# A change to a kernel

A Trainium2 kernel in raw Bass. Each change is traced through the code before it is run; then its result is given, and at the end why.

## The inputs

The reference program's inputs, by name, type and shape:

~~~text
x: float32 [128, 128, 64]
adj: float32 [128, 128, 128]
nodemask: float32 [128, 128]
L0_gnn_W1: float32 [128, 192]
L0_gnn_b1: float32 [192]
L0_gnn_W2: float32 [192, 64]
L0_gnn_b2: float32 [64]
L1_gnn_W0: float32 [64, 128]
L1_gnn_b0: float32 [128]
L1_gnn_W1: float32 [128, 128]
L1_gnn_b1: float32 [128]
L1_gnn_W2: float32 [128, 128]
L1_gnn_b2: float32 [128]
L1_gnn_Wout: float32 [128, 64]
L1_gnn_bout: float32 [64]
L2_gnn_weight: float32 [64, 64]
L2_gnn_bias: float32 [64]
L2_gnn_gamma: float32 [64]
L2_gnn_beta: float32 [64]
L3_gnn_t: float32 []
L3_gnn_W1: float32 [128, 64]
L3_gnn_b1: float32 [64]
L3_gnn_W2: float32 [64, 64]
L3_gnn_b2: float32 [64]
L3_gnn_E1: float32 [128, 64]
L3_gnn_be1: float32 [64]
L3_gnn_E2: float32 [64, 1]
L3_gnn_be2: float32 [1]
~~~

## The kernel

This version passes the check below. Parts that the changes do not touch are left out, as marked.

~~~python
import concourse.bass as bass
from concourse import mybir
from contextlib import ExitStack
F32 = mybir.dt.float32
F16 = mybir.dt.float16
I32 = mybir.dt.int32
ALU = mybir.AluOpType
ACT = mybir.ActivationFunctionType
AX = mybir.AxisListType
def gnn_stack_kernel(nc, a, out):
    B, N, F = a["x"].shape
    H = a["L0_gnn_W2"].shape[0]
    D1 = a["L1_gnn_W0"].shape[1]
    GS = 4
    NG = B // GS
    NI = NG // 2
    SC = 4
    EPS = 1e-5
    KEY = 257.0
    XC = 512
    NXC = B * F // XC
    GX = XC // F
    ctx = ExitStack()
    with ctx:
        def sb(name, shape, dt=F32):
            return ctx.enter_context(nc.sbuf_tensor(name, shape, dt))
        def sem(name):
            return ctx.enter_context(nc.semaphore(name))
        x = sb("x_all", [N, B * F])
        adjT = sb("adjT_all", [N, B * N])
        ident = sb("ident", [N, N])
        ident16 = sb("ident16", [N, N], F16)
        rankw = sb("rankw", [N, N], F16)
        ones16 = sb("ones16", [N, N], F16)
        ones = sb("ones", [N, N])
        key_i = sb("key_i", [N, N // SC + 1], I32)
        slot_key = sb("slot_key", [N, N // SC + 1])
        eps_col = sb("eps_col", [N, 1])
        w1a = sb("w1a", [F, H])
        w1b = sb("w1b", [F, H])
# ... lines 41 to 73 left out
        sgn = sb("sgn", [N, GS * N], F16)
        mask = sb("mask", [N, 2, GS * N], F16)
        rs = sb("rs", [N, 2, GS, SC, N], F16)
        onehot = sb("onehot", [N, (N // SC) * SC * N], F16)
        y = onehot[:, :].bitcast(F32)
        maxdeg = sb("maxdeg", [1, GS])
        maxdeg_i = sb("maxdeg_i", [1, GS], I32)
        chunks = sb("chunks", [1, B], I32)
        neg_slots = sb("neg_slots", [1, GS], F16)
        neg_pad = sb("neg_pad", [N, 2, GS])
        h0 = sb("h0", [N, GS * F])
        hT0 = sb("hT0", [F + 1, 2, GS * N])
        ac32 = sb("ac32", [N, 2, 2 * H])
        ac_hi = sb("ac_hi", [N, 4, 2 * H], F16)
        ac_lo = sb("ac_lo", [N, 4, 2 * H], F16)
        acc = sb("acc", [N, 4, 2 * H])
        hm = sb("hm", [N, 2, H])
        hmTa = sb("hmTa", [N, 2, N])
        hmTb = sb("hmTb", [H - N + 1, 2, GS * N])
        hn = sb("hn", [N, 2, (GS + 1) * F])
        hT = hT0
        msg = adj_in
        hid = sb("hid", [N, 2, GS * N])
        upd = sb("upd", [N, 2, GS * F])
        ss = sb("ss", [N, B])
        tmp = rs[:, :, :, :, :].bitcast(F32).rearrange("p u q t j -> p (u q t j)")\
            .rearrange("p (a c) -> p a c", c=XC)
        stat = sb("stat", [N, 6, F])
        bank = [ctx.enter_context(nc.psum_tensor(f"bank{n}", [N, 512], F32)) for n in range(8)]
# ... lines 103 to 106 left out
        ds = bass.ds
# ... lines 108 to 124 left out
        def row(ap, n):
            return ap.rearrange("(a n) -> a n", a=1)
        def spread(ap, n):
            return ap.unsqueeze(0).broadcast_to([N, n])
# ... lines 129 to 143 left out
        ALL_W = 16 * len(loads)
# ... lines 145 to 151 left out
        def layernorm_scales(dve, n):
# ... lines 153 to 155 left out
            v.tensor_tensor(dif[:, :], m0, m1, ALU.subtract)
            v.tensor_tensor(var[:, :], q0, q1, ALU.add).then_inc(s_lnstep, 1)
            dve.wait_ge(s_lnstep, 2 * n - 1)
            v.scalar_tensor_tensor(out=dif[:, :], in0=dif[:, :], scalar=F / 4.0, in1=dif[:, :],
                                   op0=ALU.mult, op1=ALU.mult).then_inc(s_lnstep, 1)
            dve.wait_ge(s_lnstep, 2 * n)
            v.tensor_tensor(var[:, :], var[:, :], dif[:, :], ALU.add).then_inc(s_var64, 1)
            dve.wait_ge(s_std, n)
            v.reciprocal(rstd[:, :], std[:, :]).then_inc(s_rstd, 1)
            dve.wait_ge(s_rstd, n)
            v.scalar_tensor_tensor(out=nmr[:, :], in0=msum[:, :], scalar=-0.5, in1=rstd[:, :],
                                   op0=ALU.mult, op1=ALU.mult).then_inc(s_ln, 1)
        def stats(b):
            return nc.vector.bn_stats(bn6[:, ds(b, 1), :].rearrange("p a t -> p (a t)"), x[:, ds(b * F, F)])
        with nc.Block() as block:
            @block.sync
            def _(sp):
                load_adj(sp, 0, 0)
                for n in range(4):
                    sp.dma_start(x3[:, 32 * n:32 * n + 32, :], x_v[:, 32 * n:32 * n + 32, :]).then_inc(s_x[n], 16)
                load_adj(sp, 1, 1)
            @block.gpsimd
            def _(pool):
                g = nc.gpsimd
                g.memset(ident[:, :], 0.0)
                g.memset(ident16[:, :], 0.0)
                g.memset(rankw[:, :], 1.0).then_inc(s_pstep, 1)
                pool.wait_ge(s_pstep, 1)
                for m in (ident, ident16):
                    g.affine_select(out=m[:, :], in_=m[:, :], compare_op=ALU.not_equal, fill=1.0,
                                    base=0, pattern=[[-1, N]], channel_multiplier=1)
                g.affine_select(out=rankw[:, :], in_=rankw[:, :], compare_op=ALU.is_ge, fill=0.0,
                                base=0, pattern=[[1, N]], channel_multiplier=-1).then_inc(s_pstep, 1)
                pool.wait_ge(s_pstep, 2)
                g.affine_select(out=rankw[:, :], in_=rankw[:, :], compare_op=ALU.not_equal, fill=KEY,
                                base=0, pattern=[[-1, N]], channel_multiplier=1)
                g.memset(ones16[:, :], 1.0)
                g.memset(ones[:, :], 1.0)
                g.memset(eps_col[:, :], EPS)
                g.memset(hn[:, :, 0:F], 0.0)
                g.iota(key_i[:, :], pattern=[[SC, N // SC + 1]], base=int(KEY), channel_multiplier=0)\
                 .then_inc(s_const, 1)
                pool.wait_ge(s_wmax, 1)
                g.partition_all_reduce(wmax_all[:, :], wmax[:, :], N, bass.bass_isa.ReduceOp.max)\
                 .then_inc(s_wall, 1)
            @block.scalar
            def _(act):
                for dst, src in loads:
                    act.dma_start(dst, src).then_inc(s_w, 16)
                act.wait_ge(s_const, 1)
                layernorm_std(act, 1)
            @block.tensor
            def _(pe):
                pe.wait_ge(s_const, 1)
                pe.wait_ge(s_w, ALL_W)
                nc.tensor.transpose(bank[0][:, 0:N], nm_in[:, :], ident[:, :]).then_inc(s_nmT, 1)
                pe.wait_ge(s_nm, 1)
                nc.tensor.matmul(bank[1][:, 0:B], ones[:, :], nm[:, :], start=True, stop=True).then_inc(s_cnt, 1)
            @block.vector
            def _(dve):
# ... lines 216 to 230 left out
                dve.wait_ge(s_nmT, 1)
                v.tensor_copy(nm[:, :], bank[0][:, 0:B]).then_inc(s_nm, 1)
                dve.wait_ge(s_cnt, 1)
                settled(v.tensor_reduce(cnt_col[:, :], bank[1][:, 0:B], AX.X, ALU.add))
# ... lines 235 to 259 left out
        s_nop = sem("slot_count_step")
        s_n = sem("slot_counts_ready")
        s_np = sem("padding_counted")
        s_npad = sem("padding_copied")
        s_h = sem("h_normalised")
        s_hTp = sem("h_transposed")
        s_hT = sem("h_transpose_copied")
        s_AC = sem("AC_product_made")
        s_hi = sem("AC_high_part_made")
        s_lo = sem("AC_low_part_made")
        s_acc0 = sem("sum_initialised")
        s_G = sem("onehot_chunk_made")
        s_dA = sem("edges_in_bank0")
        s_dB = sem("edges_in_bank1")
        s_fA = sem("bank0_summed")
        s_fB = sem("bank1_summed")
        s_hm = sem("neighbour_sum_ready")
        s_T = sem("sum_transposed")
        s_hmT = sem("sum_transpose_copied")
        s_W2 = sem("layer0_update_made")
        s_x0 = sem("x_updated_layer0")
        s_bn0 = sem("layer1_stats_made")
        pT, pU = bank[6][:, 0:2 * N], bank[7][:, 0:F]
        pA3, pDeg, pH, pAC, pPad = bank[3], bank[4], bank[5], bank[2], bank[4]
        def known(v):
            return isinstance(v, int)
        def pe_adj(pe, g, p, use):
            pe.wait_ge(s_adj[p], use * 16 + 16)
            pe.wait_ge(s_rs, g)
            for q in range(GS):
                last = nc.tensor.transpose(pA3[:, q * N:(q + 1) * N], adj_in[:, p, q * N:(q + 1) * N], ident[:, :])
            last.then_inc(s_adjTp, 1)
        def pe_rank(pe, g, p):
            pe.wait_ge(s_mask, g + 1)
            pe.wait_ge(s_npad, g)
            pe.wait_ge(s_h, g + 1)
            pe.wait_ge(s_hT, g)
            nc.tensor.matmul(pA3[:, :], rankw[:, :], mask[:, p, :], start=True, stop=True)
            nc.tensor.matmul(pDeg[0:1, :], ones16[:, 0:1], mask[:, p, :], start=True, stop=True)
            nc.tensor.matmul(pDeg[F:F + 1, :], ones16[:, 0:1], mask[:, p, :], start=True, stop=True)\
              .then_inc(s_rank, 1)
            for q in range(GS):
                last = nc.tensor.transpose(pH[0:F, q * N:(q + 1) * N], h0[:, q * F:(q + 1) * F], ident[:, :])
            last.then_inc(s_hTp, 1)
        def pe_pad(pe, g, p):
            pe.wait_ge(s_n, g + 1)
            pe.wait_ge(s_deg, g + 1)
            nc.tensor.matmul(pPad[:, 0:GS], ones16[0:1, :], neg_slots[0:1, :], start=True, stop=False)
            for q in range(GS):
                last = nc.tensor.matmul(pPad[:, q:q + 1], mask[:, p, q * N:(q + 1) * N], ones16[:, 0:1],
                                        start=False, stop=(q == GS - 1))
            last.then_inc(s_np, 1)
        def pe_ac(pe, b, g, p, q):
            pe.wait_ge(s_hT, g + 1)
            pe.wait_ge(s_hi, b)
            nc.tensor.matmul(pAC[:, 0:2 * H], hT0[:, p, q * N:(q + 1) * N], wac[:, :], start=True, stop=True)\
              .then_inc(s_AC, 1)
        def pe_transpose_sum(pe, b, par):
            pe.wait_ge(s_hm, b + 1)
            pe.wait_ge(s_hmT, b)
            nc.tensor.transpose(pT[:, 0:N], hm[:, par, 0:N], ident[:, :])
            nc.tensor.transpose(pT[0:H - N, N:2 * N], hm[:, par, N:H], ident[:, :]).then_inc(s_T, 1)
        def pe_update(pe, b, g, p, q):
            pe.wait_ge(s_hmT, b + 1)
            pe.wait_ge(s_deg, g + 1)
            pe.wait_ge(s_x0, b)
            nc.tensor.matmul(pU, hmTa[:, q % 2, :], w2a[:, :], start=True, stop=False)
            nc.tensor.matmul(pU, hmTb[:, p, q * N:(q + 1) * N], w2b[:, :], start=False, stop=True).then_inc(s_W2, 1)
        def pe_slots(pe, b, g, q, cnt, prev):
            pe.wait_ge(s_lo, b + 1)
            pe.wait_ge(s_n, g + 1)
            n = pe.value_load(chunks[0:1, ds(b, 1)], min_val=2, max_val=N // SC)
            with pe.Fori(0, n) as c:
                pe.reg_mov(prev, cnt)
                pe.reg_add(cnt, cnt, 1)
                for half, (ps, free, done) in enumerate(((bank[0], s_fA, s_dA), (bank[1], s_fB, s_dB))):
                    pe.wait_ge(free, prev)
                    for k, part in enumerate((ac_hi, ac_lo)):
                        nc.tensor.matmul(ps[:, 0:2 * H].rearrange("p (t h) -> p t h", t=2), ident16[:, :],
                                         part[:, q, 0:H].unsqueeze(1).broadcast_to([N, 2, H]),
                                         start=(k == 0), stop=False)
                    if half == 0:
                        pe.wait_ge(s_G, cnt)
                    for t in range(2):
                        hot = onehot[:, ds(c * (SC * N) + (2 * half + t) * N, N)]
                        for k, part in enumerate((ac_hi, ac_lo)):
                            last = nc.tensor.matmul(ps[:, t * H:(t + 1) * H], hot, part[:, q, H:2 * H],
                                                    start=False, stop=(k == 1 and t == 1))
                    last.then_inc(done, 1)
        def around(i, body, *more):
            for u in range(2):
                g = 2 * i + u
                for q in range(GS):
                    nxt = None if known(g) and g == NG - 1 else g + 1
                    body(8 * i + 4 * u + q, g, u, q, nxt, 1 - u, i if u == 0 else i + 1)
        def all_iterations(eng, body):
            around(0, body)
            with eng.Fori(1, NI - 1) as i:
                around(i, body)
            around(NI - 1, body)
        def group_of(b, g, u, q, back):
            r = q - back
            if 0 <= r < GS:
                return g, u, r
            return (g - 1, 1 - u, r + GS) if r < 0 else (g + 1, 1 - u, r - GS)
        def act_adj(act, g, p):
            act.wait_ge(s_adjTp, g + 1)
            nc.scalar.activation(adjT[:, ds(g * (GS * N), GS * N)], pA3[:, :], ACT.Copy)
            nc.scalar.activation(sgn[:, :], pA3[:, :], ACT.Sign).then_inc(s_sg, 1)
            act.wait_ge(s_sg, g + 1)
            nc.scalar.activation(mask[:, p, :], sgn[:, :], ACT.Relu).then_inc(s_mask, 1)
            act.wait_ge(s_hTp, g)
            for q in range(GS):
                last = nc.scalar.activation(h0[:, q * F:(q + 1) * F], x[:, ds((g * GS + q) * F, F)], ACT.Relu,
                                            bias=nmr[:, ds(g * GS + q, 1)], scale=rstd[:, ds(g * GS + q, 1)])
            last.then_inc(s_h, 1)
        def act_rank(act, g, p):
            act.wait_ge(s_rank, g + 1)
            for t in range(SC):
                last = nc.scalar.activation(rs[:, p, :, t, :], pA3[:, :].rearrange("p (q j) -> p q j", q=GS),
                                            ACT.Copy, bias=-float(t))
            last.then_inc(s_rs, 1)
            act.wait_ge(s_hTp, g + 1)
            nc.scalar.activation(hT0[0:F, p, :], pH[0:F, :], ACT.Copy).then_inc(s_hT, 1)
        def act_pad(act, g, p):
            act.wait_ge(s_np, g + 1)
            nc.scalar.activation(neg_pad[:, p, :], pPad[:, 0:GS], ACT.Copy, scale=0.5).then_inc(s_npad, 1)
        def act_degrees(act, g, p, updates):
            act.wait_ge(s_rank, g + 1)
            if updates is not None:
                act.wait_ge(s_W2, updates)
            nc.scalar.activation(hmTb[F:F + 1, p, :], pDeg[F:F + 1, :], ACT.Copy).then_inc(s_deg, 1)
        def act_ac(act, b, q):
            act.wait_ge(s_AC, b + 1)
            if not (known(b) and b < 2):
                act.wait_ge(s_lo, b - 1)
                act.wait_ge(s_acc0, b - 1)
            nc.scalar.activation(ac32[:, q % 2, :], pAC[:, 0:2 * H], ACT.Copy)
            nc.scalar.activation(ac_hi[:, q, :], pAC[:, 0:2 * H], ACT.Copy).then_inc(s_hi, 1)
        def act_init(act, b, g, p, q):
            act.wait_ge(s_npad, g + 1)
            act.wait_ge(s_hi, b + 1)
            if not (known(b) and b < 4):
                act.wait_ge(s_hm, b - 3)
            nc.scalar.activation(acc[:, q, :].rearrange("p (t h) -> p t h", t=2),
                                 ac32[:, q % 2, 0:H].unsqueeze(1).broadcast_to([N, 2, H]), ACT.Relu,
                                 scale=neg_pad[:, p, q:q + 1]).then_inc(s_acc0, 1)
        def act_sum(act, b, p, q):
            act.wait_ge(s_T, b + 1)
            nc.scalar.activation(hmTa[:, q % 2, :], pT[:, 0:N], ACT.Copy, scale=unscale[:, 0:1])
            nc.scalar.activation(hmTb[0:H - N, p, q * N:(q + 1) * N], pT[0:H - N, N:2 * N], ACT.Copy,
                                 scale=unscale[0:H - N, 0:1]).then_inc(s_hmT, 1)
        def dve_counts(dve, g):
            dve.wait_ge(s_rank, g + 1)
            nc.vector.tensor_reduce(maxdeg[:, :], pDeg[0:1, :].rearrange("p (q j) -> p q j", q=GS), AX.X, ALU.max)\
              .then_inc(s_nop, 1)
            dve.wait_ge(s_nop, 3 * g + 1)
            nc.vector.tensor_scalar(maxdeg_i[:, :], maxdeg[:, :], float(SC + 1), float(SC - 1), ALU.max, ALU.add)\
              .then_inc(s_nop, 1)
            dve.wait_ge(s_nop, 3 * g + 2)
            nc.vector.tensor_scalar(chunks[:, ds(g * GS, GS)], maxdeg_i[:, :], 2, None, ALU.arith_shift_right)\
              .then_inc(s_nop, 1)
            dve.wait_ge(s_nop, 3 * g + 3)
            if not (known(g) and g == 0):
                dve.wait_ge(s_np, g)
            nc.vector.tensor_scalar(neg_slots[:, :], chunks[:, ds(g * GS, GS)], -float(SC), None, ALU.mult)\
              .then_inc(s_n, 1)
        def dve_onehot(p, q, c):
            nc.vector.tensor_scalar(onehot[:, ds(c * (SC * N), SC * N)],
                                    rs[:, p, q, :, :].rearrange("p t j -> p (t j)"),
                                    slot_key[:, ds(c, 1)], None, ALU.is_equal).then_inc(s_G, 1)
        def dve_slots(dve, b, g, u, q, cnt, prev):
            dve.wait_ge(s_acc0, b + 1)
            dve.wait_ge(s_n, g + 1)
            n = dve.value_load(chunks[0:1, ds(b, 1)], min_val=2, max_val=N // SC)
            def chunk():
                a2 = acc[:, q, :]
                dve.wait_ge(s_dA, cnt)
                dve.wait_ge(s_fB, prev)
                nc.vector.scalar_tensor_tensor(out=a2, in0=bank[0][:, 0:2 * H], scalar=0.0, in1=a2,
                                               op0=ALU.min, op1=ALU.add).then_inc(s_fA, 1)
                dve.wait_ge(s_dB, cnt)
                dve.wait_ge(s_fA, cnt)
                nc.vector.scalar_tensor_tensor(out=a2, in0=bank[1][:, 0:2 * H], scalar=0.0, in1=a2,
                                               op0=ALU.min, op1=ALU.add).then_inc(s_fB, 1)
            with dve.Fori(0, n - 1) as c:
                dve.reg_mov(prev, cnt)
                dve.reg_add(cnt, cnt, 1)
                dve_onehot(u, q, c + 1)
                chunk()
            dve.reg_mov(prev, cnt)
            dve.reg_add(cnt, cnt, 1)
            if not (known(b) and b == B - 1):
                g1, p1, q1 = group_of(b, g, u, q, -1)
                dve.wait_ge(s_rs, g1 + 1)
                dve_onehot(p1, q1, 0)
            chunk()
        def dve_update(dve, b):
            xb = x[:, ds(b * F, F)]
            dve.wait_ge(s_x0, b)
            dve.wait_ge(s_W2, b + 1)
            nc.vector.tensor_tensor(xb, pU, xb, ALU.add).then_inc(s_x0, 1)
            if not (known(b) and b == 0):
                stats(b - 1)
        def pool_low(pool, b, q):
            pool.wait_ge(s_hi, b + 1)
            nc.gpsimd.tensor_tensor(ac_lo[:, q, :], ac32[:, q % 2, :], ac_hi[:, q, :], ALU.subtract)\
              .then_inc(s_lo, 1)
        def pool_sum(pool, b, g, q, total):
            pool.wait_ge(s_n, g + 1)
            n = pool.value_load(chunks[0:1, ds(b, 1)], min_val=2, max_val=N // SC)
            pool.reg_add(total, total, n)
            pool.wait_ge(s_fB, total)
            nc.gpsimd.tensor_tensor(hm[:, q % 2, :], acc[:, q, 0:H], acc[:, q, H:2 * H], ALU.add).then_inc(s_hm, 1)
        with nc.Block() as block:
            @block.sync
            def _(sp):
                with sp.Fori(1, NI) as i:
                    for p in range(2):
                        sp.wait_ge(s_adjTp, 2 * i + p - 1)
                        load_adj(sp, 2 * i + p, p)
            @block.tensor
            def _(pe):
                cnt, prev = pe.alloc_register("pe_chunk"), pe.alloc_register("pe_chunk_before")
                pe.reg_mov(cnt, 0)
                pe_adj(pe, 0, 0, 0)
                pe_rank(pe, 0, 0)
                pe_pad(pe, 0, 0)
                pe_ac(pe, 0, 0, 0, 0)
                pe_ac(pe, 1, 0, 0, 1)
                def step(b, g, u, q, nxt, p, use):
                    if nxt is not None:
                        if q == 0:
                            pe_adj(pe, nxt, p, use)
                        if q == 1:
                            pe_rank(pe, nxt, p)
                        if q == 3:
                            pe_pad(pe, nxt, p)
                    if not (known(b) and b + 2 >= B):
                        pe_ac(pe, b + 2, *group_of(b, g, u, q, -2))
                    if not (known(b) and b < 2):
                        pe_transpose_sum(pe, b - 2, q % 2)
                    if not (known(b) and b < 3):
                        pe_update(pe, b - 3, *group_of(b, g, u, q, 3))
                    pe_slots(pe, b, g, q, cnt, prev)
                all_iterations(pe, step)
                pe_transpose_sum(pe, B - 2, 0)
                pe_update(pe, B - 3, NG - 1, 1, 1)
                pe_transpose_sum(pe, B - 1, 1)
                pe_update(pe, B - 2, NG - 1, 1, 2)
                pe_update(pe, B - 1, NG - 1, 1, 3)
            @block.scalar
            def _(act):
                act_adj(act, 0, 0)
                act_rank(act, 0, 0)
                act_degrees(act, 0, 0, None)
                act_pad(act, 0, 0)
                act_ac(act, 0, 0)
                act_ac(act, 1, 1)
                act_init(act, 0, 0, 0, 0)
                def step(b, g, u, q, nxt, p, use):
                    if nxt is not None:
                        if q == 0:
                            act_adj(act, nxt, p)
                        if q == 1:
                            act_rank(act, nxt, p)
                        if q == 3:
                            act_degrees(act, nxt, p, None if known(nxt) and nxt < 2 else GS * nxt - GS)
                    if not (known(b) and b + 2 >= B):
                        act_ac(act, b + 2, (q + 2) % GS)
                    if not (known(b) and b < 2):
                        act_sum(act, b - 2, *group_of(b, g, u, q, 2)[1:])
                    if nxt is not None and q == 3:
                        act_pad(act, nxt, p)
                    if not (known(b) and b + 1 >= B):
                        act_init(act, b + 1, *group_of(b, g, u, q, -1))
                all_iterations(act, step)
                act_sum(act, B - 2, 1, 2)
                act_sum(act, B - 1, 1, 3)
            @block.vector
            def _(dve):
                cnt, prev = dve.alloc_register("dve_chunk"), dve.alloc_register("dve_chunk_before")
                dve.reg_mov(cnt, 0)
                dve_counts(dve, 0)
                dve.wait_ge(s_rs, 1)
                dve_onehot(0, 0, 0)
                def step(b, g, u, q, nxt, p, use):
                    if nxt is not None and q == 2:
                        dve_counts(dve, nxt)
                    dve_slots(dve, b, g, u, q, cnt, prev)
                    if not (known(b) and b < 3):
                        dve_update(dve, b - 3)
                all_iterations(dve, step)
                for b in range(B - 3, B):
                    dve_update(dve, b)
                dve.wait_ge(s_x0, B)
                stats(B - 1).then_inc(s_bn0, 1)
            @block.gpsimd
            def _(pool):
                total = pool.alloc_register("pool_chunks")
                pool.reg_mov(total, 0)
                pool_low(pool, 0, 0)
                pool_low(pool, 1, 1)
                def step(b, g, u, q, nxt, p, use):
                    if not (known(b) and b + 2 >= B):
                        pool_low(pool, b + 2, (q + 2) % GS)
                    pool_sum(pool, b, g, q, total)
                all_iterations(pool, step)
# ... lines 568 to 572 left out
        ST = 8
        def norm_graph(s_done, u, b, q, last):
            ins = nc.scalar.activation(hn[:, u, (q + 1) * F:(q + 2) * F], x[:, ds((b + q) * F, F)], ACT.Relu,
                                       bias=nmr[:, ds(b + q, 1)], scale=rstd[:, ds(b + q, 1)])
            if last:
                ins.then_inc(s_done, 1)
        def grp(u, i):
            return 2 * i + u
        with nc.Block() as block:
# ... lines 582 to 612 left out
            def _(act):
                layernorm_std(act, 2)
                act.wait_ge(s_ln, 2)
                for u in range(2):
                    for q in range(GS):
                        norm_graph(s_hn1[u], u, GS * u, q, q == GS - 1)
                def group_pair(i, more):
                    for st in range(ST):
                        for u in range(2):
                            if st in (0, 2, 4, 6):
                                act.wait_ge(s_p1[u], ST * i + st + 1)
                            ps = bank[4 * u + (st % 2)]
                            if st == 0:
                                nc.scalar.activation(hT[0:F, u, :], ps[0:F, :], ACT.Copy).then_inc(s_c1[u], 1)
                            elif st in (2, 4, 6):
                                nc.scalar.activation(hid[:, u, :], ps[:, :], ACT.Relu).then_inc(s_c1[u], 1)
                            elif more:
                                q = st // 2
                                norm_graph(s_hn1[u], u, GS * grp(u, i + 1), q, q == GS - 1)
                with act.Fori(0, NI - 1) as i:
                    group_pair(i, True)
                group_pair(NI - 1, False)
# ... lines 635 to 681 left out
            def _(pe):
                with pe.Fori(0, NI) as i:
                    for st in range(2):
                        for u in range(2):
                            ps = bank[4 * u + st]
                            b0 = GS * grp(u, i)
                            pe.wait_ge(s_c2[u], 2 * i + st)
                            if st == 0:
                                pe.wait_ge(s_hn2[u], i + 1)
                            for q in range(GS):
                                cols = slice(q * N, (q + 1) * N)
                                if st == 0:
                                    hq = hn[:, u, (q + 1) * F:(q + 2) * F]
                                    nc.tensor.matmul(ps[0:F, cols], hq, adjT[:, ds((b0 + q) * N, N)],
                                                     start=True, stop=False)
                                    last = nc.tensor.matmul(ps[0:F, cols], hq, ident[:, :], start=False, stop=True)
                                else:
                                    last = nc.tensor.matmul(ps[:, q * F:(q + 1) * F], hT[:, u, cols], l2w[:, :],
                                                            start=True, stop=True)
                            last.then_inc(s_p2[u], 1)
            @block.scalar
            def _(act):
                layernorm_std(act, 3)
                act.wait_ge(s_ln, 3)
                for u in range(2):
                    for q in range(GS):
                        norm_graph(s_hn2[u], u, GS * u, q, q == GS - 1)
                def group_pair(i, more):
                    if more:
                        for u in range(2):
                            act.wait_ge(s_p2[u], 2 * i + 1)
                            for q in range(GS):
                                norm_graph(s_hn2[u], u, GS * grp(u, i + 1), q, q == GS - 1)
                    for u in range(2):
                        b0 = GS * grp(u, i)
                        act.wait_ge(s_p2[u], 2 * i + 2)
                        nc.scalar.activation(y[:, ds(b0 * F, GS * F)], bank[4 * u + 1][:, 0:GS * F], ACT.Copy)
                        act.wait_ge(s_n2[u], i)
                        nc.scalar.activation(upd[:, u, :], bank[4 * u + 1][:, 0:GS * F], ACT.Square)\
                          .then_inc(s_c2[u], 1)
                with act.Fori(0, NI - 1) as i:
                    group_pair(i, True)
                group_pair(NI - 1, False)
            @block.vector
            def _(dve):
                dve.wait_ge(s_bn1, NI)
                layernorm_scales(dve, 3)
                with dve.Fori(0, NI) as i:
                    for u in range(2):
                        dve.wait_ge(s_p2[u], 2 * i + 1)
                        nc.vector.tensor_copy(hT[0:F, u, :], bank[4 * u][0:F, :]).then_inc(s_c2[u], 1)
                    for u in range(2):
                        dve.wait_ge(s_c2[u], 2 * i + 2)
                        nc.vector.tensor_reduce(ss[:, ds(GS * grp(u, i), GS)],
                                                upd[:, u, :].rearrange("p (q f) -> p q f", q=GS), AX.X, ALU.add)\
                          .then_inc(s_n2[u], 1)
# ... lines 738 to 753 left out
        def yc(c):
            return y[:, ds(c * XC, XC)]
# ... lines 756 to 763 left out
            def _(pe):
                def add(ps, k, src, ready, done, first, last):
                    pe.wait_ge(ready, k + 1)
                    nc.tensor.matmul(ps[:, :], ones[:, :], src, start=first, stop=last).then_inc(done, 1)
                for ps, off, ready, done in ((bank[0], 0, s_ym, s_yms), (bank[1], 2, s_dm, s_dms)):
                    add(ps, 0, tmp[:, off, :], ready, done, True, False)
                    for k in range(1, NXC):
                        add(ps, k, tmp[:, off + k % 2, :], ready, done, False, k == NXC - 1)
# ... lines 772 to 810 left out
            def _(act):
                act.activation(ss[:, :], ss[:, :], ACT.Sqrt).then_inc(s_nrm, 1)
                for c in range(NXC):
                    act.wait_ge(s_d, c + 1)
                    if c >= 2:
                        act.wait_ge(s_dms, c - 1)
                    act.activation(tmp[:, 2 + c % 2, :], yc(c), ACT.Square).then_inc(s_dq, 1)
                act.wait_ge(s_vb, 5)
                act.activation(stat[:, 4, :], stat[:, 3, :], ACT.Sqrt, bias=eps_col[:, 0:1]).then_inc(s_var, 1)
                layernorm_std(act, 4)
            @block.gpsimd
            def _(pool):
                g = nc.gpsimd
                for c in range(NXC):
                    pool.wait_ge(s_y, c + 1)
                    if c >= 2:
                        pool.wait_ge(s_yms, c - 1)
                    g.tensor_tensor(g3(tmp[:, c % 2, :]), g3(yc(c)), per_graph(nm, c), ALU.mult).then_inc(s_ym, 1)
                for c in range(NXC):
                    pool.wait_ge(s_dq, c + 1)
                    t = g3(tmp[:, 2 + c % 2, :])
                    g.tensor_tensor(t, t, per_graph(nm, c), ALU.mult).then_inc(s_dm, 1)
                with pool.Fori(0, NXC) as c:
                    pool.wait_ge(s_ya, c + 1)
                    g.tensor_tensor(g3(yc(c)), g3(yc(c)), per_feature(beta[:, :]), ALU.add).then_inc(s_yb, 1)
                    pool.wait_ge(s_yb, c + 1)
                    g.tensor_tensor(g3(yc(c)), g3(yc(c)), per_graph(nm, c), ALU.mult).then_inc(s_yc, 1)
# ... lines 838 to 843 left out
            def _(pe):
                with pe.Fori(0, NI) as i:
                    for st in range(3):
                        for u in range(2):
                            ps = bank[4 * u + st]
                            b0 = GS * grp(u, i)
                            pe.wait_ge(s_c3[u], 3 * i + st)
                            if st == 0:
                                pe.wait_ge(s_hn3[u], i + 1)
                                for q in range(GS):
                                    cols = slice(q * N, (q + 1) * N)
                                    hq = hn[:, u, (q + 1) * F:(q + 2) * F]
                                    nc.tensor.matmul(ps[:, cols], hn[:, u, q * F:(q + 2) * F],
                                                     adjT[:, ds((b0 + q) * N, N)], start=True, stop=True)
                                    last = nc.tensor.transpose(ps[0:F, cols], hq, ident[:, :])
                            elif st == 1:
                                last = nc.tensor.matmul(ps[0:F, :], l3w1[:, :], msg[:, u, :], start=True, stop=True)
                            else:
                                for q in range(GS):
                                    cols = slice(q * N, (q + 1) * N)
                                    last = nc.tensor.matmul(ps[:, q * F:(q + 1) * F], hT[:, u, cols], l3w2[:, :],
                                                            start=True, stop=True)
                            last.then_inc(s_p3[u], 1)
            @block.scalar
            def _(act):
                nc.scalar.activation(std[:, 0:1], eps_col[:, 0:1], ACT.Tanh)
                act.wait_ge(s_ln, 4)
                for u in range(2):
                    for q in range(GS):
                        norm_graph(s_hn3[u], u, GS * u, q, q == GS - 1)
                def group_pair(i, more):
                    for u in range(2):
                        act.wait_ge(s_p3[u], 3 * i + 2)
                        nc.scalar.activation(hT[0:F, u, :], bank[4 * u + 1][0:F, :], ACT.Tanh, bias=l3b1[:, 0:1])\
                          .then_inc(s_c3[u], 1)
                        if more:
                            for q in range(GS):
                                norm_graph(s_hn3[u], u, GS * grp(u, i + 1), q, q == GS - 1)
                with act.Fori(0, NI - 1) as i:
                    group_pair(i, True)
                group_pair(NI - 1, False)
            @block.vector
            def _(dve):
                with dve.Fori(0, NI) as i:
                    for u in range(2):
                        dve.wait_ge(s_p3[u], 3 * i + 1)
                        nc.vector.tensor_copy(msg[:, u, :], bank[4 * u][:, :]).then_inc(s_c3[u], 1)
                    for u in range(2):
                        dve.wait_ge(s_p3[u], 3 * i + 3)
                        dve.wait_ge(s_out[u], 16 * i)
                        nc.vector.tensor_tensor(upd[:, u, :], bank[4 * u + 2][:, 0:GS * F],
                                                x[:, ds(GS * grp(u, i) * F, GS * F)], ALU.add).then_inc(s_c3[u], 1)
            @block.sync
            def _(sp):
                with sp.Fori(0, NI) as i:
                    for u in range(2):
                        sp.wait_ge(s_c3[u], 3 * i + 3)
                        sp.dma_start(out_v[:, ds(GS * grp(u, i), GS), :],
                                     upd[:, u, :].rearrange("p (q f) -> p q f", q=GS)).then_inc(s_out[u], 16)
                for u in range(2):
                    sp.wait_ge(s_out[u], 16 * NI)
_INS = ["x", "adj", "nodemask", "L0_gnn_W1", "L0_gnn_b1", "L0_gnn_W2", "L0_gnn_b2",
# ... lines 906 to 908 left out
_OUTS = [((128, 128, 64), "float32")]
def kernel(**inputs):
# ... lines 911 to 916 left out
    for name in _INS:
        v = _np.ascontiguousarray(inputs[name])
        arrays[f"in_{name}_dram"] = v
        args[name] = nc.dram_tensor(f"in_{name}_dram", v.shape, _mybir.dt.from_np(v.dtype), kind="ExternalInput").ap()
    outs = [nc.dram_tensor(f"out_{i}_dram", s, _mybir.dt.from_np(_np.dtype(d)), kind="ExternalOutput").ap()
# ... lines 922 to 926 left out
~~~

## The check

Each version is built for the chip and then run in the instruction-level simulator with its race detector on. The run must end, and the outputs must be finite and agree with the reference within bounds. A version can fail by a data race, a semaphore race, a deadlock, NaN or inf, wrong values, a read of memory that it has not written, or a refusal by the build. The simulator fills memory that was never written with NaN and refuses most reads of bytes that still belong to an earlier tile.

## Change 1, to the kernel above

~~~diff
--- before.py
+++ after.py
@@ -14,7 +14,10 @@
     GS = 4
     NG = B // GS
     NI = NG // 2
-    SC = 4
+    BANKS = [(0, 0, 2), (1, 2, 2), (5, 4, 2), (6, 6, 1)]
+    SC = 7
+    MAXC = -(-N // SC)
+    DIV, SH = 9363, 16
     EPS = 1e-5
     KEY = 257.0
     XC = 512
@@ -33,8 +36,8 @@
         rankw = sb("rankw", [N, N], F16)
         ones16 = sb("ones16", [N, N], F16)
         ones = sb("ones", [N, N])
-        key_i = sb("key_i", [N, N // SC + 1], I32)
-        slot_key = sb("slot_key", [N, N // SC + 1])
+        key_i = sb("key_i", [N, MAXC + 1], I32)
+        slot_key = sb("slot_key", [N, MAXC + 1])
         eps_col = sb("eps_col", [N, 1])
         w1a = sb("w1a", [F, H])
         w1b = sb("w1b", [F, H])
@@ -74,8 +77,8 @@
         sgn = sb("sgn", [N, GS * N], F16)
         mask = sb("mask", [N, 2, GS * N], F16)
         rs = sb("rs", [N, 2, GS, SC, N], F16)
-        onehot = sb("onehot", [N, (N // SC) * SC * N], F16)
-        y = onehot[:, :].bitcast(F32)
+        onehot = sb("onehot", [N, MAXC * SC * N], F16)
+        y = onehot[:, 0:2 * B * F].bitcast(F32)
         maxdeg = sb("maxdeg", [1, GS])
         maxdeg_i = sb("maxdeg_i", [1, GS], I32)
         chunks = sb("chunks", [1, B], I32)
@@ -86,17 +89,17 @@
         ac32 = sb("ac32", [N, 2, 2 * H])
         ac_hi = sb("ac_hi", [N, 4, 2 * H], F16)
         ac_lo = sb("ac_lo", [N, 4, 2 * H], F16)
-        acc = sb("acc", [N, 4, 2 * H])
+        acc = sb("acc", [N, 4, 4 * H])
         hm = sb("hm", [N, 2, H])
         hmTa = sb("hmTa", [N, 2, N])
         hmTb = sb("hmTb", [H - N + 1, 2, GS * N])
         hn = sb("hn", [N, 2, (GS + 1) * F])
         hT = hT0
         msg = adj_in
-        hid = sb("hid", [N, 2, GS * N])
-        upd = sb("upd", [N, 2, GS * F])
+        hid = acc[:, 0:2, 0:GS * N]
+        upd = acc[:, 2:4, 0:GS * F]
         ss = sb("ss", [N, B])
-        tmp = rs[:, :, :, :, :].bitcast(F32).rearrange("p u q t j -> p (u q t j)")\
+        tmp = rs[:, :, :, :, :].rearrange("p u q t j -> p (u q t j)")[:, 0:8 * XC].bitcast(F32)\
             .rearrange("p (a c) -> p a c", c=XC)
         stat = sb("stat", [N, 6, F])
         bank = [ctx.enter_context(nc.psum_tensor(f"bank{n}", [N, 512], F32)) for n in range(8)]
@@ -193,7 +196,7 @@
                 g.memset(ones[:, :], 1.0)
                 g.memset(eps_col[:, :], EPS)
                 g.memset(hn[:, :, 0:F], 0.0)
-                g.iota(key_i[:, :], pattern=[[SC, N // SC + 1]], base=int(KEY), channel_multiplier=0)\
+                g.iota(key_i[:, :], pattern=[[SC, MAXC + 1]], base=int(KEY), channel_multiplier=0)\
                  .then_inc(s_const, 1)
                 pool.wait_ge(s_wmax, 1)
                 g.partition_all_reduce(wmax_all[:, :], wmax[:, :], N, bass.bass_isa.ReduceOp.max)\
@@ -269,38 +272,37 @@
         s_lo = sem("AC_low_part_made")
         s_acc0 = sem("sum_initialised")
         s_G = sem("onehot_chunk_made")
-        s_dA = sem("edges_in_bank0")
-        s_dB = sem("edges_in_bank1")
-        s_fA = sem("bank0_summed")
-        s_fB = sem("bank1_summed")
+        s_done = [sem(f"edges_in_bank{k}") for k, _, _ in BANKS]
+        s_free = [sem(f"bank{k}_summed") for k, _, _ in BANKS]
+        s_half = sem("neighbour_sums_paired")
         s_hm = sem("neighbour_sum_ready")
         s_T = sem("sum_transposed")
         s_hmT = sem("sum_transpose_copied")
         s_W2 = sem("layer0_update_made")
         s_x0 = sem("x_updated_layer0")
         s_bn0 = sem("layer1_stats_made")
-        pT, pU = bank[6][:, 0:2 * N], bank[7][:, 0:F]
-        pA3, pDeg, pH, pAC, pPad = bank[3], bank[4], bank[5], bank[2], bank[4]
+        pT, pU = bank[2][:, 0:2 * N], bank[7][:, 0:F]
+        pA3, pDeg, pH, pAC, pPad = bank[3], bank[4], bank[4], bank[2], bank[4]
         def known(v):
             return isinstance(v, int)
         def pe_adj(pe, g, p, use):
             pe.wait_ge(s_adj[p], use * 16 + 16)
             pe.wait_ge(s_rs, g)
+            pe.wait_ge(s_h, g + 1)
+            pe.wait_ge(s_npad, g)
             for q in range(GS):
                 last = nc.tensor.transpose(pA3[:, q * N:(q + 1) * N], adj_in[:, p, q * N:(q + 1) * N], ident[:, :])
             last.then_inc(s_adjTp, 1)
+            for q in range(GS):
+                last = nc.tensor.transpose(pH[0:F, q * N:(q + 1) * N], h0[:, q * F:(q + 1) * F], ident[:, :])
+            last.then_inc(s_hTp, 1)
         def pe_rank(pe, g, p):
             pe.wait_ge(s_mask, g + 1)
-            pe.wait_ge(s_npad, g)
-            pe.wait_ge(s_h, g + 1)
-            pe.wait_ge(s_hT, g)
+            pe.wait_ge(s_hT, g + 1)
             nc.tensor.matmul(pA3[:, :], rankw[:, :], mask[:, p, :], start=True, stop=True)
             nc.tensor.matmul(pDeg[0:1, :], ones16[:, 0:1], mask[:, p, :], start=True, stop=True)
             nc.tensor.matmul(pDeg[F:F + 1, :], ones16[:, 0:1], mask[:, p, :], start=True, stop=True)\
               .then_inc(s_rank, 1)
-            for q in range(GS):
-                last = nc.tensor.transpose(pH[0:F, q * N:(q + 1) * N], h0[:, q * F:(q + 1) * F], ident[:, :])
-            last.then_inc(s_hTp, 1)
         def pe_pad(pe, g, p):
             pe.wait_ge(s_n, g + 1)
             pe.wait_ge(s_deg, g + 1)
@@ -312,11 +314,14 @@
         def pe_ac(pe, b, g, p, q):
             pe.wait_ge(s_hT, g + 1)
             pe.wait_ge(s_hi, b)
+            if not (known(b) and b < 4):
+                pe.wait_ge(s_hmT, b - 3)
             nc.tensor.matmul(pAC[:, 0:2 * H], hT0[:, p, q * N:(q + 1) * N], wac[:, :], start=True, stop=True)\
               .then_inc(s_AC, 1)
         def pe_transpose_sum(pe, b, par):
             pe.wait_ge(s_hm, b + 1)
-            pe.wait_ge(s_hmT, b)
+            if not (known(b) and b + 4 > B):
+                pe.wait_ge(s_hi, b + 4)
             nc.tensor.transpose(pT[:, 0:N], hm[:, par, 0:N], ident[:, :])
             nc.tensor.transpose(pT[0:H - N, N:2 * N], hm[:, par, N:H], ident[:, :]).then_inc(s_T, 1)
         def pe_update(pe, b, g, p, q):
@@ -325,27 +330,32 @@
             pe.wait_ge(s_x0, b)
             nc.tensor.matmul(pU, hmTa[:, q % 2, :], w2a[:, :], start=True, stop=False)
             nc.tensor.matmul(pU, hmTb[:, p, q * N:(q + 1) * N], w2b[:, :], start=False, stop=True).then_inc(s_W2, 1)
-        def pe_slots(pe, b, g, q, cnt, prev):
+        def pe_chunk(pe, q, c, cnt, prev):
+            pe.reg_mov(prev, cnt)
+            pe.reg_add(cnt, cnt, 1)
+            for k, (n_bank, first, slots) in enumerate(BANKS):
+                ps = bank[n_bank]
+                pe.wait_ge(s_free[k], prev)
+                for e, part in enumerate((ac_hi, ac_lo)):
+                    nc.tensor.matmul(ps[:, 0:slots * H].rearrange("p (t h) -> p t h", t=slots), ident16[:, :],
+                                     part[:, q, 0:H].unsqueeze(1).broadcast_to([N, slots, H]),
+                                     start=(e == 0), stop=False)
+                if k == 0:
+                    pe.wait_ge(s_G, cnt)
+                for t in range(slots):
+                    hot = onehot[:, ds(c * (SC * N) + (first + t) * N, N)]
+                    for e, part in enumerate((ac_hi, ac_lo)):
+                        last = nc.tensor.matmul(ps[:, t * H:(t + 1) * H], hot, part[:, q, H:2 * H],
+                                                start=False, stop=(e == 1 and t == slots - 1))
+                last.then_inc(s_done[k], 1)
+        def pe_slots(pe, b, g, q, cnt, prev, between):
             pe.wait_ge(s_lo, b + 1)
             pe.wait_ge(s_n, g + 1)
-            n = pe.value_load(chunks[0:1, ds(b, 1)], min_val=2, max_val=N // SC)
-            with pe.Fori(0, n) as c:
-                pe.reg_mov(prev, cnt)
-                pe.reg_add(cnt, cnt, 1)
-                for half, (ps, free, done) in enumerate(((bank[0], s_fA, s_dA), (bank[1], s_fB, s_dB))):
-                    pe.wait_ge(free, prev)
-                    for k, part in enumerate((ac_hi, ac_lo)):
-                        nc.tensor.matmul(ps[:, 0:2 * H].rearrange("p (t h) -> p t h", t=2), ident16[:, :],
-                                         part[:, q, 0:H].unsqueeze(1).broadcast_to([N, 2, H]),
-                                         start=(k == 0), stop=False)
-                    if half == 0:
-                        pe.wait_ge(s_G, cnt)
-                    for t in range(2):
-                        hot = onehot[:, ds(c * (SC * N) + (2 * half + t) * N, N)]
-                        for k, part in enumerate((ac_hi, ac_lo)):
-                            last = nc.tensor.matmul(ps[:, t * H:(t + 1) * H], hot, part[:, q, H:2 * H],
-                                                    start=False, stop=(k == 1 and t == 1))
-                    last.then_inc(done, 1)
+            n = pe.value_load(chunks[0:1, ds(b, 1)], min_val=2, max_val=MAXC)
+            with pe.Fori(0, n - 1) as c:
+                pe_chunk(pe, q, c, cnt, prev)
+            between()
+            pe_chunk(pe, q, n - 1, cnt, prev)
         def around(i, body, *more):
             for u in range(2):
                 g = 2 * i + u
@@ -368,6 +378,9 @@
             nc.scalar.activation(sgn[:, :], pA3[:, :], ACT.Sign).then_inc(s_sg, 1)
             act.wait_ge(s_sg, g + 1)
             nc.scalar.activation(mask[:, p, :], sgn[:, :], ACT.Relu).then_inc(s_mask, 1)
+            act.wait_ge(s_hTp, g + 1)
+            nc.scalar.activation(hT0[0:F, p, :], pH[0:F, :], ACT.Copy).then_inc(s_hT, 1)
+        def act_h(act, g):
             act.wait_ge(s_hTp, g)
             for q in range(GS):
                 last = nc.scalar.activation(h0[:, q * F:(q + 1) * F], x[:, ds((g * GS + q) * F, F)], ACT.Relu,
@@ -379,11 +392,9 @@
                 last = nc.scalar.activation(rs[:, p, :, t, :], pA3[:, :].rearrange("p (q j) -> p q j", q=GS),
                                             ACT.Copy, bias=-float(t))
             last.then_inc(s_rs, 1)
-            act.wait_ge(s_hTp, g + 1)
-            nc.scalar.activation(hT0[0:F, p, :], pH[0:F, :], ACT.Copy).then_inc(s_hT, 1)
         def act_pad(act, g, p):
             act.wait_ge(s_np, g + 1)
-            nc.scalar.activation(neg_pad[:, p, :], pPad[:, 0:GS], ACT.Copy, scale=0.5).then_inc(s_npad, 1)
+            nc.scalar.activation(neg_pad[:, p, :], pPad[:, 0:GS], ACT.Copy, scale=0.25).then_inc(s_npad, 1)
         def act_degrees(act, g, p, updates):
             act.wait_ge(s_rank, g + 1)
             if updates is not None:
@@ -401,8 +412,8 @@
             act.wait_ge(s_hi, b + 1)
             if not (known(b) and b < 4):
                 act.wait_ge(s_hm, b - 3)
-            nc.scalar.activation(acc[:, q, :].rearrange("p (t h) -> p t h", t=2),
-                                 ac32[:, q % 2, 0:H].unsqueeze(1).broadcast_to([N, 2, H]), ACT.Relu,
+            nc.scalar.activation(acc[:, q, :].rearrange("p (t h) -> p t h", t=4),
+                                 ac32[:, q % 2, 0:H].unsqueeze(1).broadcast_to([N, 4, H]), ACT.Relu,
                                  scale=neg_pad[:, p, q:q + 1]).then_inc(s_acc0, 1)
         def act_sum(act, b, p, q):
             act.wait_ge(s_T, b + 1)
@@ -413,13 +424,15 @@
             dve.wait_ge(s_rank, g + 1)
             nc.vector.tensor_reduce(maxdeg[:, :], pDeg[0:1, :].rearrange("p (q j) -> p q j", q=GS), AX.X, ALU.max)\
               .then_inc(s_nop, 1)
-            dve.wait_ge(s_nop, 3 * g + 1)
-            nc.vector.tensor_scalar(maxdeg_i[:, :], maxdeg[:, :], float(SC + 1), float(SC - 1), ALU.max, ALU.add)\
+            dve.wait_ge(s_nop, 4 * g + 1)
+            nc.vector.tensor_scalar(maxdeg[:, :], maxdeg[:, :], float(SC + 1), float(SC - 1), ALU.max, ALU.add)\
               .then_inc(s_nop, 1)
-            dve.wait_ge(s_nop, 3 * g + 2)
-            nc.vector.tensor_scalar(chunks[:, ds(g * GS, GS)], maxdeg_i[:, :], 2, None, ALU.arith_shift_right)\
+            dve.wait_ge(s_nop, 4 * g + 2)
+            nc.vector.tensor_scalar(maxdeg_i[:, :], maxdeg[:, :], float(DIV), None, ALU.mult).then_inc(s_nop, 1)
+            dve.wait_ge(s_nop, 4 * g + 3)
+            nc.vector.tensor_scalar(chunks[:, ds(g * GS, GS)], maxdeg_i[:, :], SH, None, ALU.arith_shift_right)\
               .then_inc(s_nop, 1)
-            dve.wait_ge(s_nop, 3 * g + 3)
+            dve.wait_ge(s_nop, 4 * g + 4)
             if not (known(g) and g == 0):
                 dve.wait_ge(s_np, g)
             nc.vector.tensor_scalar(neg_slots[:, :], chunks[:, ds(g * GS, GS)], -float(SC), None, ALU.mult)\
@@ -431,17 +444,17 @@
         def dve_slots(dve, b, g, u, q, cnt, prev):
             dve.wait_ge(s_acc0, b + 1)
             dve.wait_ge(s_n, g + 1)
-            n = dve.value_load(chunks[0:1, ds(b, 1)], min_val=2, max_val=N // SC)
+            n = dve.value_load(chunks[0:1, ds(b, 1)], min_val=2, max_val=MAXC)
             def chunk():
-                a2 = acc[:, q, :]
-                dve.wait_ge(s_dA, cnt)
-                dve.wait_ge(s_fB, prev)
-                nc.vector.scalar_tensor_tensor(out=a2, in0=bank[0][:, 0:2 * H], scalar=0.0, in1=a2,
-                                               op0=ALU.min, op1=ALU.add).then_inc(s_fA, 1)
-                dve.wait_ge(s_dB, cnt)
-                dve.wait_ge(s_fA, cnt)
-                nc.vector.scalar_tensor_tensor(out=a2, in0=bank[1][:, 0:2 * H], scalar=0.0, in1=a2,
-                                               op0=ALU.min, op1=ALU.add).then_inc(s_fB, 1)
+                for k, (n_bank, _, slots) in enumerate(BANKS):
+                    sums = acc[:, q, (k % 2) * 2 * H:(k % 2) * 2 * H + slots * H]
+                    dve.wait_ge(s_done[k], cnt)
+                    if k < 2:
+                        dve.wait_ge(s_free[k + 2], prev)
+                    else:
+                        dve.wait_ge(s_free[k - 2], cnt)
+                    nc.vector.scalar_tensor_tensor(out=sums, in0=bank[n_bank][:, 0:slots * H], scalar=0.0, in1=sums,
+                                                   op0=ALU.min, op1=ALU.add).then_inc(s_free[k], 1)
             with dve.Fori(0, n - 1) as c:
                 dve.reg_mov(prev, cnt)
                 dve.reg_add(cnt, cnt, 1)
@@ -467,9 +480,13 @@
               .then_inc(s_lo, 1)
         def pool_sum(pool, b, g, q, total):
             pool.wait_ge(s_n, g + 1)
-            n = pool.value_load(chunks[0:1, ds(b, 1)], min_val=2, max_val=N // SC)
+            n = pool.value_load(chunks[0:1, ds(b, 1)], min_val=2, max_val=MAXC)
             pool.reg_add(total, total, n)
-            pool.wait_ge(s_fB, total)
+            for k in range(len(BANKS)):
+                pool.wait_ge(s_free[k], total)
+            nc.gpsimd.tensor_tensor(acc[:, q, 0:2 * H], acc[:, q, 0:2 * H], acc[:, q, 2 * H:4 * H], ALU.add)\
+              .then_inc(s_half, 1)
+            pool.wait_ge(s_half, b + 1)
             nc.gpsimd.tensor_tensor(hm[:, q % 2, :], acc[:, q, 0:H], acc[:, q, H:2 * H], ALU.add).then_inc(s_hm, 1)
         with nc.Block() as block:
             @block.sync
@@ -497,20 +514,21 @@
                             pe_pad(pe, nxt, p)
                     if not (known(b) and b + 2 >= B):
                         pe_ac(pe, b + 2, *group_of(b, g, u, q, -2))
-                    if not (known(b) and b < 2):
-                        pe_transpose_sum(pe, b - 2, q % 2)
-                    if not (known(b) and b < 3):
-                        pe_update(pe, b - 3, *group_of(b, g, u, q, 3))
-                    pe_slots(pe, b, g, q, cnt, prev)
+                    def between():
+                        if not (known(b) and b < 1):
+                            pe_transpose_sum(pe, b - 1, (q - 1) % 2)
+                        if not (known(b) and b < 2):
+                            pe_update(pe, b - 2, *group_of(b, g, u, q, 2))
+                    pe_slots(pe, b, g, q, cnt, prev, between)
                 all_iterations(pe, step)
-                pe_transpose_sum(pe, B - 2, 0)
-                pe_update(pe, B - 3, NG - 1, 1, 1)
                 pe_transpose_sum(pe, B - 1, 1)
                 pe_update(pe, B - 2, NG - 1, 1, 2)
                 pe_update(pe, B - 1, NG - 1, 1, 3)
             @block.scalar
             def _(act):
+                act_h(act, 0)
                 act_adj(act, 0, 0)
+                act_h(act, 1)
                 act_rank(act, 0, 0)
                 act_degrees(act, 0, 0, None)
                 act_pad(act, 0, 0)
@@ -527,14 +545,15 @@
                             act_degrees(act, nxt, p, None if known(nxt) and nxt < 2 else GS * nxt - GS)
                     if not (known(b) and b + 2 >= B):
                         act_ac(act, b + 2, (q + 2) % GS)
-                    if not (known(b) and b < 2):
-                        act_sum(act, b - 2, *group_of(b, g, u, q, 2)[1:])
                     if nxt is not None and q == 3:
                         act_pad(act, nxt, p)
                     if not (known(b) and b + 1 >= B):
                         act_init(act, b + 1, *group_of(b, g, u, q, -1))
+                    if q == 1 and not (known(g) and g + 2 >= NG):
+                        act_h(act, g + 2)
+                    if not (known(b) and b < 1):
+                        act_sum(act, b - 1, *group_of(b, g, u, q, 1)[1:])
                 all_iterations(act, step)
-                act_sum(act, B - 2, 1, 2)
                 act_sum(act, B - 1, 1, 3)
             @block.vector
             def _(dve):
@@ -547,10 +566,10 @@
                     if nxt is not None and q == 2:
                         dve_counts(dve, nxt)
                     dve_slots(dve, b, g, u, q, cnt, prev)
-                    if not (known(b) and b < 3):
-                        dve_update(dve, b - 3)
+                    if not (known(b) and b < 2):
+                        dve_update(dve, b - 2)
                 all_iterations(dve, step)
-                for b in range(B - 3, B):
+                for b in range(B - 2, B):
                     dve_update(dve, b)
                 dve.wait_ge(s_x0, B)
                 stats(B - 1).then_inc(s_bn0, 1)
~~~

### Trace

1. Hunks in order.
- Header: SC 4→7, MAXC = 19, DIV 9363, SH 16, slot banks 0, 1, 5, 6.
- key_i and slot_key take 20 columns. onehot becomes [N, 17024] F16 and y is its first 16384 elements.
- acc becomes [N, 4, 768]; hid and upd become slices of it. tmp is the first 4096 F16 of rs.
- Semaphores: s_done[4], s_free[4] and s_half. pT moves to bank 2 (with pAC) and pH to bank 4 (with pDeg and pPad).
- PE: pe_adj also transposes h0; pe_rank waits s_hT g+1; pe_ac waits s_hmT b-3; pe_transpose_sum loses `wait_ge(s_hmT, b)` and gains s_hi b+4; pe_chunk and `between` are new.
- ACT: act_h is split out, the hT0 copy moves to act_adj, the pad scale is 0.25, init writes 4 copies, act_sum runs one graph behind.
- DVE: a multiply and shift for chunks, four bank sums, dve_update at b-2. Pool: s_half and a pairwise add.

2. Shapes. B = N = 128, F = 64. hmTb has H-N+1 rows and its row F holds degrees, so H = 192. Two slots need 384 fp32, inside one bank. hid needs 512 of 768 columns in acc slots 0:2, and upd needs 256 in slots 2:4, so they are disjoint. rs has 7168 F16, above 4096. onehot 17024 covers y's 16384.

3. Space. rs +6144, onehot +1280, acc +6144, hid -4096, upd -2048 gives about +7.4 KB less the key tables. Lines 41 to 73 are left out, so no total can be formed.

4. Chunk count. Is floor((d+6)/7) exact? d=8: 14·9363 = 131082, shifted by 16 gives 2. d=127: 133·9363 = 1245279 gives 19. d=126: 132·9363 = 1235916 gives 18. d=128: 1254642 gives 19. All products are below 2^24, so fp32 is exact. s_nop rises 4 per group and the waits read 4g+1 to 4g+4. Closed.

5. Sum arithmetic. Slots 0-1 and 4-5 add into acc 0:384, slots 2-3 into 384:768, and slot 6 into 384:576. Padding is divided by 4 and written in four copies. Pool adds halves, waits `s_half, b + 1`, then adds the pair. Keys 257+7c against rank minus t cover each rank once. Values match.

6. DVE ordering on acc. k=2 waits s_free[0] at cnt and k=3 waits s_free[1] at cnt. k=0 and k=1 wait s_free[2] and s_free[3] at prev. The Pool waits all four at total, and act_init for b+4 waits s_hm b+1. Closed. onehot chunk 0 for b+1 is rewritten in the last chunk of b; n ≥ 2, so PE's read of chunk 0 was passed by the s_done waits.

7. Bank 4. pe_adj(g) waits `s_npad, g`, after pe_pad(g-1), which itself waited s_n and s_deg, so the old pDeg readers are done. pe_rank(g) waits `s_hT, g + 1`, so pH is read before pDeg overwrites it. pe_pad waits s_n and s_deg. Closed.

8. h0 and hT0. act_h(0) precedes act_adj(0), so s_h = 1 when pe_adj(0) needs it. act_h(g+2) at q=1 waits s_hTp ≥ g+2, which pe_adj(g+1) gave at q=0. hT0[p] was last read by pe_ac(4g-1), issued in PE step 4g-3, ahead of the pe_adj whose s_hTp gates the copy. Closed.

9. Could the loop deadlock? In step b, PE's transpose_sum(b-1) needs s_hi b+3, made by act_ac(b+2), which ACT issues before act_sum(b-1). It also needs s_hm b, from pool_sum(b-1), whose chunks ended in PE step b-1. pe_ac(b+2) needs s_hmT b-1, made by act_sum(b-2) in ACT step b-1. act_init(b+1) needs s_hm b-2. pe_update(b-2) needs s_x0 b-2, made by dve_update(b-3) in DVE step b-1. Each points backward, so there is no cycle.

10. Bank 2, first and middle trips. pT and pAC share it. Step 2: pe_ac(4) waits s_hmT ≥ 1, and only sum 0 was transposed. Step 60: pe_ac(62) waits s_hmT ≥ 59, so act_sum(58) has read pT. transpose_sum(59) then waits s_hi ≥ 63, so pAC of graph 62 is read. The removed s_hmT wait is thus supplied indirectly by pe_ac in the same step. For transpose_sum(59) the old wait was also s_hmT ≥ 59. Closed for the middle.

11. Bank 2, last trips. `if not (known(b) and b + 2 >= B): pe_ac(...)` omits pe_ac at steps 126 and 127. `if not (known(b) and b + 4 > B)` also drops s_hi for sums 125, 126 and 127. So in step 126 transpose_sum(125) waits only `s_hm, 126`. What orders act_sum(124)'s read of pT before this write?

12. Candidates for that order. In step 125, pe_ac(127) waits s_hmT ≥ 124, covering sums up to 123. transpose_sum(124) follows, then pe_update(123) waits s_hmT ≥ 124 and s_x0 ≥ 123. The last chunk of 125 waits s_free and s_G. Step 126 waits s_lo ≥ 127, which pool_low(126) made in Pool step 124, then s_n, s_free and s_G. s_hmT ≥ 125 is first waited by pe_update(124), after transpose_sum(125).

13. Is there an indirect path through ACT? act_sum(124) is the last item of ACT step 125, after act_init(126). s_hm ≥ 126 needs DVE's slots of 125, which need s_acc0 ≥ 126, from act_init(125) in ACT step 124. DVE's slots of 126, which may free banks for PE, need s_acc0 ≥ 127, from act_init(126), still ahead of act_sum(124). DVE's update before them needs W2 of 123. Nothing on DVE, Pool or PE depends on act_sum(124) by then.

14. The same gap repeats. transpose_sum(126) in step 127 follows pe_update(124), with s_hmT ≥ 125, while act_sum(125) would raise it to 126. transpose_sum(127) after the loop follows pe_update(125), with s_hmT ≥ 126, while act_sum(126) is needed. Three PE writes of bank 2, columns 0:256, stand unordered against ACT reads of the same bytes. The Trainium skill's PSUM page says engines on one bank and quadrant must be kept apart by semaphores, and that the hardware does not arbitrate.

15. Remaining places. hm[par] is rewritten by pool_sum(b) after chunks of b, which PE issues after transpose_sum(b-2). hmTa[q%2]: act_sum(b) waits s_T ≥ b+1, after pe_update(b-2) in PE order. rs[p] is rewritten after s_rank, which follows all the s_G waits of the old group. pU is guarded by s_x0. act_degrees waits W2 = 4g, given in PE step 4g+1. All close.

16. Weighing. Arithmetic, shapes and progress hold. The fault is the lost s_hmT wait in the final three transposes. In time the copy would usually finish a chunk earlier, so values may well come out right, but no semaphore orders the pair. A detector of unordered accesses should report a race on bank 2 near graph 125. The unformed space total is the lesser risk.

Verdict before the run: it fails with a data race (chance of passing: 17 in 100).

### Result

The version failed with a data race.

~~~text
PsumBankConflict: PSUM bank conflict (core 0): PE WRITE(bank2) and the earlier Activation READ(bank2) both use PSUM bank 2, partitions 0-31, and nothing orders them: the earlier instruction is Activation instruction #1201 and engine PE is only synchronized with Activation instructions through #1199.
Prior Instruction I-5785 : ACT Activation out=[dt.float32@hmTb_set+512:[[1024, 64], [1, 128]]] in=[dt.float32@bank2_set+128:[[512, 64], [1, 128]], 0, dt.float32@unscale_set:[[1, 64], [1, 1]], 0] func=ActivationFunctionType.Copy  update:S[sum_transpose_copied]++1
Current Instruction I-4933 :  PE Matmult wait:S[neighbour_sum_ready]>=126 out=[dt.float32@bank2_set:[[512, 128], [1, 128]]] in=[dt.float32@ident_set:[[128, 128], [1, 128]], dt.float32@hm_set+192:[[384, 128], [1, 128]]] start_tensor_calc=True stop_tensor_calc=True is_transpose=True tile_size=(128, 128) tile_position=(0, 0) 
~~~

## Trying a fix

Step 11 names it: I-5785 is `act_sum(124)`'s second copy from `pT`, #1201; I-4933 is `transpose_sum(125)`, waiting only for 126. Synchronization through #1199 fits step 13's `act_init(126)`. Restoring `wait_ge(s_hmT, b)` inside `pe_transpose_sum` also covers step 14's two repeats.

~~~diff
--- before.py
+++ after.py
@@ -321,4 +321,5 @@
         def pe_transpose_sum(pe, b, par):
             pe.wait_ge(s_hm, b + 1)
+            pe.wait_ge(s_hmT, b)
             if not (known(b) and b + 4 > B):
                 pe.wait_ge(s_hi, b + 4)
~~~

The restored wait makes sums 125, 126 and 127 wait for 125, 126 and 127 finished copies, so each earlier `pT` read precedes the overwrite. No cycle appears: `act_sum(b - 1)` needs only `transpose_sum(b - 1)`, issued one step earlier, and middle trips already had this order through `s_hi`. The run stopped near graph 125, so the later layers, with `hid`, `upd`, `tmp` and `y` on shared storage, remain the main risk. Chance of passing: 88 in 100.

The patched version passed the check.

The pass bears out that `transpose_sum(125)` lacked this wait, and the check found no second fault behind it; the patched version was not run on a chip. Sums 126 and 127 were not tested alone. The patch cures the fault and gives up nothing, since middle trips had the order already. In the forecast, "needs only `transpose_sum(b - 1)`" holds for its wait; ACT also issues `act_init(b + 1)` first.

## Why change 1 failed

The rule comes from the message and the Trainium skill's PSUM page: two engines on one bank and quadrant need an order. In the kernel before the change, the unconditional `pe.wait_ge(s_hmT, b)` in `pe_transpose_sum` gave it.

A chip has no order here either. By that page an overlap raises PSUM_COLLISION and corrupts reads, and an early transpose would overwrite unread sums. Whether timing produces this is not run.

The trace in hindsight. Steps 11 to 13 decided it: they name b = 125, `act_sum(124)` and `act_init(126)`, and the message bears them out.

Step 3 left the space total open; the build went through, which settles it.

To carry over. When a wait on reused memory, such as a shared PSUM bank, is replaced by one that another call supplies, check the first and last trips, where guards such as `b + 2 >= B` may skip that call while the memory is still written.
